# A change to a kernel

A Trainium2 kernel in raw Bass. Each change is traced through the code before it is run; then its result is given, and at the end why.

## The inputs

From the reference program:

~~~python
kernel_name = 'mk_recurrent_d2_jaxref_r4_5af280'
~~~

The reference program's inputs, by name, type and shape:

~~~text
L0_attn_x: float32 [2, 2048, 256]
L0_attn_W_Q: float32 [256, 256]
L0_attn_W_K: float32 [256, 256]
L0_attn_W_V: float32 [256, 256]
L0_attn_W_o: float32 [256, 256]
L0_ffn_centroids: float32 [8, 256]
L0_ffn_ln_g: float32 [8, 256]
L0_ffn_ln_b: float32 [8, 256]
L0_ffn_w1: float32 [8, 1024, 256]
L0_ffn_b1: float32 [8, 1024]
L0_ffn_w2: float32 [8, 256, 1024]
L0_ffn_b2: float32 [8, 256]
L1_attn_Wqkv: float32 [256, 768]
L1_attn_bqkv: float32 [768]
L1_attn_Wproj: float32 [256, 256]
L1_attn_bproj: float32 [256]
L1_ffn_norm_weight: float32 [256]
L1_ffn_gate_weight: bfloat16 [8, 256]
L1_ffn_gate_bias: bfloat16 [8]
L1_ffn_mlp1_weight: bfloat16 [8, 512, 256]
L1_ffn_mlp1_bias: bfloat16 [8, 512]
L1_ffn_mlp2_weight: bfloat16 [8, 256, 256]
L1_ffn_mlp2_bias: bfloat16 [8, 256]
~~~

## The kernel

This version passes the check below. Parts that the changes do not touch are left out, as marked.

~~~python
from contextlib import ExitStack
import numpy as np
import concourse.bass as bass
from concourse import mybir
F32 = mybir.dt.float32
BF16 = mybir.dt.bfloat16
I32 = mybir.dt.int32
U32 = mybir.dt.uint32
ALU = mybir.AluOpType
ACT = mybir.ActivationFunctionType
AX = mybir.AxisListType
P = 128
D = 256
KD = D // P
H = 16
DH = D // H
HG = 4
NG = H // HG
GW = HG * DH
S = 2048
NB = 2
TS = S // P
# ... lines 23 to 30 left out
CH = 512
CT = CH // P
NC = S // CH
NPART = 6
KR = NPART * DH
MR = 2
# ... lines 37 to 56 left out
class Core:
    def __init__(self, nc, stack):
        self.nc, self.stack, self.held = nc, stack, []
    def sb(self, name, shape, dt=F32, stack=None):
        return (stack or self.stack).enter_context(self.nc.sbuf_tensor(name, shape, dt))
    def ps(self, name, cols, dt=F32, stack=None):
        return (stack or self.stack).enter_context(self.nc.psum_tensor(name, [P, cols], dt))
    def sem(self, name):
        return self.stack.enter_context(self.nc.semaphore(name))
# ... lines 66 to 72 left out
    def dram(self, name, shape, dt=F32):
        return self.nc.dram_tensor(name, shape, dt).ap()
# ... lines 75 to 81 left out
    T.cst = core.sb("cst", [P, C_COLS])
    T.idb = core.sb("idb", [P, P], BF16)
    T.mqb = core.sb("mqb", [P, P], BF16)
    T.mkb = core.sb("mkb", [P, P], BF16)
    T.zero = core.sb("zero", [P, D])
    T.idf = T.cst[:, C_ID:C_ID + P]
# ... lines 88 to 102 left out
def row_stats(core, dve, X2, bs, mean, dif, var, stat, merged):
# ... lines 104 to 108 left out
    dve.tensor_tensor(dif[:, :], bs[:, :, 1], bs[:, :, 4], ALU.subtract).then_inc(merged, 1)
# ... lines 110 to 116 left out
def norm_project(core, T, L, x_dram, w_dram, X):
    nc = core.nc
    W3 = 3 * D
    with ExitStack() as st:
        sb = lambda n, s, d=F32: core.sb(f"a{L}_{n}", s, d, st)
        ps = lambda n, c, d=F32: core.ps(f"a{L}_{n}", c, d, st)
        sem = lambda n: core.phase_sem(f"a{L}_{n}")
# ... lines 124 to 155 left out
        if L:
# ... lines 157 to 163 left out
            passed = sem("passed")
# ... lines 165 to 170 left out
        with nc.Block() as block:
            @block.sync
            def _(sp):
                for q in range(4):
                    sp.dma_start(X[:, 8 * q:8 * q + 8, :], xd[:, 8 * q:8 * q + 8, :]).then_inc(x_in[q], 16)
# ... lines 176 to 195 left out
                for b in range(NB):
                    with sp.Fori(0, TS // 2) as i:
                        for u in range(2):
                            n = b * TS + 2 * i + u
                            dst = T.qkv[b * NG:b * NG + NG].rearrange("g p t c -> p g t c")[
                                :, :, bass.ds(2 * i + u, 1), :]
                            src = qs[u][:, :].rearrange("p (g t c) -> p g t c", g=NG, t=1)
                            if L == 0:
                                sp.wait_ge(left_act, n + 3)
                                sp.wait_ge(left_dve, n + 3)
                                sp.dma_start(dst, src).then_inc(out[u], 16)
                            else:
                                sp.wait_ge(biased, n + 3)
                                sp.dma_start(dst[:, :, :, 2 * GW:3 * GW],
                                             src[:, :, :, 2 * GW:3 * GW]).then_inc(out[u], 16)
                                sp.wait_ge(turned_even, n + 1)
                                sp.sem_inc(passed, 1)
                                sp.wait_ge(turned_odd, n + 3)
                                sp.sem_inc(passed, 1)
# ... lines 215 to 218 left out
                sp.dma_start(T.xn_dram.rearrange("(t p) d -> p t d", p=P), X[:, :, :]).then_inc(xn_out, 16)
# ... lines 220 to 349 left out
        sb = lambda n, s, d=F32: core.sb(f"n_{n}", s, d, st)
        sem = lambda n: core.phase_sem(f"n_{n}")
# ... lines 352 to 371 left out
def scores_of_layer1(core, T, X):
    nc = core.nc
    with ExitStack() as st:
        sb = lambda n, s, d=F32: core.sb(f"r_{n}", s, d, st)
        ps = lambda n, c, d=F32: core.ps(f"r_{n}", c, d, st)
        sem = lambda n: core.phase_sem(f"r_{n}")
# ... lines 378 to 399 left out
        scored = sem("scored")
# ... lines 401 to 405 left out
        with nc.Block() as block:
# ... lines 407 to 412 left out
            def _(dve):
# ... lines 414 to 423 left out
                with dve.Fori(0, NT // 2) as i:
# ... lines 425 to 429 left out
                    for u in range(2):
                        n = 2 * i + u
                        dve.wait_ge(scored, n + 3)
# ... lines 433 to 437 left out
            def _(act):
# ... lines 439 to 449 left out
                with act.Fori(0, NT // 2) as i:
                    for u in range(2):
                        n = 2 * i + u
                        act.wait_ge(transposed, n + 1)
                        act.wait_ge(scored, n + 1)
                        act.copy(nT[u][:, :], psT[u][:, 0:D]).then_inc(copied, 1)
            @block.tensor
            def _(pe):
                pe.sem_inc(scored, 2)
                pe.wait_ge(tab_in, 48)
                with pe.Fori(0, NT // 2) as i:
                    for u in range(2):
# ... lines 462 to 464 left out
                        for k in range(KD):
                            t = pe.transpose(psT[u][:, k * P:k * P + P], nf2[:, bass.ds(n * D + k * P, P)],
                                             T.idb[:, :])
                        t.then_inc(transposed, 1)
                    for u in range(2):
# ... lines 470 to 475 left out
                        m.then_inc(scored, 1)
        core.end_phase()
def route(core, T, L):
# ... lines 479 to 482 left out
    with ExitStack() as st:
        sb = lambda n, s, d=F32: core.sb(f"t{L}_{n}", s, d, st)
        ps = lambda n, c, d=F32: core.ps(f"t{L}_{n}", c, d, st)
        sem = lambda n: core.phase_sem(f"t{L}_{n}")
# ... lines 487 to 502 left out
        psR = ps("psR", 512)
        psS = ps("psS", 512)
        step = sem("step")
# ... lines 506 to 514 left out
        with nc.Block() as block:
            @block.vector
            def _(dve):
                done = [0]
                def then(ins):
                    done[0] += 1
                    ins.then_inc(step, 1)
                    dve.wait_ge(step, done[0])
                then(dve.tensor_copy(aff[:, :, :], T.aff[:, :, :]))
                for c in range(NCH):
                    ohc = oh[:, c * NT:(c + 1) * NT, :]
                    then(dve.tensor_reduce(mx[:, c, :], aff[:, :, :], AX.X, ALU.max))
                    then(dve.tensor_tensor(eq[:, :, :], aff[:, :, :], bc(mx[:, c, :], 2, NE), ALU.is_ge))
                    then(dve.tensor_tensor(eq[:, :, :], eq[:, :, :], bc(pick, 1, NT), ALU.mult))
                    then(dve.tensor_reduce(pk[:, :], eq[:, :, :], AX.X, ALU.max))
# ... lines 530 to 535 left out
                then(dve.tensor_copy(tot[:, :, :].rearrange("p t e -> p (t e)"), psS[:, 0:NV * NE]))
                src, sh, k = tot, 1, 0
                while sh < NV:
                    dst = run[k % 2]
                    dve.tensor_copy(dst[:, 0:sh, :], src[:, 0:sh, :])
                    then(dve.tensor_tensor(dst[:, sh:NV, :], src[:, sh:NV, :], src[:, 0:NV - sh, :], ALU.add))
                    src, sh, k = dst, 2 * sh, k + 1
                count = src[:, NV - 1, :]
                then(dve.tensor_tensor(over[:, :, :], bc(count, 2, NV), bc(k128, 1, NE), ALU.is_gt))
                then(dve.tensor_reduce(nt_e[:, :], over[:, :, :], AX.X, ALU.add))
                prev, sh, j = nt_e, 1, 0
                while sh < NE:
                    dst = cum[j % 2]
                    dve.tensor_copy(dst[:, 0:sh], prev[:, 0:sh])
                    then(dve.tensor_tensor(dst[:, sh:NE], prev[:, sh:NE], prev[:, 0:NE - sh], ALU.add))
                    prev, sh, j = dst, 2 * sh, j + 1
                then(dve.tensor_tensor(base[:, :], prev[:, :], nt_e[:, :], ALU.subtract))
                then(dve.tensor_scalar(base[:, :], base[:, :], float(P), None, ALU.mult))
                then(dve.tensor_tensor(past[:, :, :], bc(slot, 2, NE), bc(prev[:, :], 1, NS), ALU.is_ge))
                then(dve.tensor_reduce(eidf[:, :], past[:, :, :], AX.X, ALU.add))
                then(dve.tensor_scalar(eidf[:, :], eidf[:, :], float(NE - 1), None, ALU.min))
                dve.tensor_copy(T.eid[:, 0:NS], eidf[:, :])
                then(dve.tensor_tensor(where[:, :, :], src[:, :, :], tot[:, :, :], ALU.subtract))
# ... lines 559 to 563 left out
                then(dve.tensor_reduce(posf[:, :], where[:, :, :], AX.X, ALU.add))
# ... lines 565 to 567 left out
                else:
                    dve.tensor_tensor(ex[:, 0, :], mx[:, 1, :], mx[:, 0, :], ALU.subtract).then_inc(differ, 1)
# ... lines 570 to 574 left out
            def _(act):
                if L:
                    act.wait_ge(differ, 1)
                    act.activation(ex[:, 1, :], ex[:, 0, :], ACT.Exp).then_inc(expd, 1)
            @block.tensor
            def _(pe):
# ... lines 581 to 583 left out
                pe.matmul(psS[:, 0:NV * NE], T.cst[:, C_ONE:C_ONE + P], flat, start=True, stop=True)\
                    .then_inc(ranked, 1)
            @block.gpsimd
            def _(pool):
                pool.wait_ge(placed, 1)
                pool.wait_ge(T.cleared[L], 16)
                for v in range(NV):
                    rows = T.nf[:, v % NT, :] if L else T.X[:, v, :]
# ... lines 592 to 596 left out
def experts0(core, T):
    nc = core.nc
    with ExitStack() as st:
        sb = lambda n, s, d=F32: core.sb(f"e0_{n}", s, d, st)
        ps = lambda n, c, d=F32: core.ps(f"e0_{n}", c, d, st)
        sem = lambda n: core.phase_sem(f"e0_{n}")
# ... lines 603 to 611 left out
        psT = ps("psT", 512)
        psH = ps("psH", 1024)
        psG = ps("psG", 1024)
        psY = ps("psY", 512)
# ... lines 616 to 632 left out
        with nc.Block() as block:
# ... lines 634 to 679 left out
            def _(act):
# ... lines 681 to 683 left out
                def affine(u, s):
# ... lines 685 to 687 left out
                    for k in range(KD):
                        a = act.activation(xT[u][:, k, :], psT[:, k * P:k * P + P], ACT.Identity,
                                           scale=gbf[:, bass.ds(e * 4 + k, 1)],
# ... lines 691 to 750 left out
def experts1(core, T):
    nc = core.nc
    with ExitStack() as st:
        sb = lambda n, s, d=F32: core.sb(f"e1_{n}", s, d, st)
        ps = lambda n, c, d=F32: core.ps(f"e1_{n}", c, d, st)
        sem = lambda n: core.phase_sem(f"e1_{n}")
# ... lines 757 to 777 left out
        psX = [ps(f"psX{u}", 1024, BF16) for u in range(2)]
        psP = ps("psP", 1024)
        psA = ps("psA", 2048, BF16)
        psY = [ps(f"psY{u}", 512) for u in range(2)]
# ... lines 782 to 791 left out
        step = sem("step")
        split = sem("split")
# ... lines 794 to 801 left out
        pair_of = lambda ap, n: ap[n] if isinstance(n, int) else ap[bass.ds(n, 1)].rearrange("n p s d -> (n p) s d")
        def over_pairs(eng, lo, hi, body):
            with eng.Fori(0, (hi - lo) // 2) as q:
# ... lines 805 to 808 left out
        with nc.Block() as block:
# ... lines 810 to 832 left out
            def _(dve):
                dve.sem_inc(clipped, 1)
                pair = psP[:, :].rearrange("p (s f) -> p s f", s=2)
                def activate(n, u):
                    def then(ins, k):
                        ins.then_inc(step, 1)
                        dve.wait_ge(step, 5 * n + k)
# ... lines 840 to 849 left out
                    then(dve.tensor_tensor(r2[:, :, :], r1[:, :, :], parts[u][:, 0], ALU.subtract), 4)
                    then(dve.tensor_scalar(parts[u][:, 1], r2[:, :, :], 0.0, None, ALU.add), 5)
                    dve.tensor_tensor(parts[u][:, 2], r2[:, :, :], parts[u][:, 1], ALU.subtract)\
                        .then_inc(split, 1)
                over_pairs(dve, 0, NP, activate)
            @block.scalar
            def _(act):
# ... lines 857 to 865 left out
                def sigmoid(n):
                    act.wait_ge(g_ready, n + 1)
                    act.activation(sg[:, :, :], g[:, :, :], ACT.Sigmoid, scale=1.702).then_inc(sig_ready, 1)
# ... lines 869 to 899 left out
            def _(pe):
# ... lines 901 to 906 left out
                expert = lambda s: pe.value_load(T.eid[0:1, s:s + 1] if isinstance(s, int) else
                                                 T.eid[0:1, bass.ds(s, 1)], min_val=0, max_val=NE - 1)
                def turn_x(n, u):
                    pe.wait_ge(x_in[u], uses(n, u) + 16)
                    pe.wait_ge(xT_ready, n + 1)
                    for s in range(2):
                        for k in range(KD):
                            c = (s * KD + k) * P
                            t = pe.transpose(psX[u][:, c:c + P], xs[u][:, s, k * P:k * P + P], T.idb[:, :])
# ... lines 916 to 927 left out
                def turn_a(n, u):
                    pe.wait_ge(split, n + 1)
                    pe.wait_ge(aT_ready, n + 1)
                    for s in range(2):
                        for a in range(NPT):
                            for k in range(KF):
                                c = s * 1024 + a * F1 + k * P
                                t = pe.transpose(psA[:, c:c + P], parts[u][:, a, s, k * P:k * P + P], T.idb[:, :])
                    t.then_inc(a_turned, 1)
                def layer2(n, u):
# ... lines 938 to 940 left out
                    for s, e in enumerate(es):
                        dst = psY[u][:, s * D:s * D + D]
                        for a in range(NPT):
                            for k in range(KF):
                                c = a * F1 + k * P
                                pe.matmul(dst, aT[:, s, c:c + P], w2f[:, bass.ds(e * (KF * D) + k * D, D)],
                                          start=(a == 0 and k == 0), stop=False)
                        m = pe.matmul(dst, row[:, :], b2h[:, bass.ds(e * D, D)], start=False, stop=True)
# ... lines 949 to 965 left out
def gate(core, T, L):
    nc = core.nc
    with ExitStack() as st:
        sb = lambda n, s, d=F32: core.sb(f"g{L}_{n}", s, d, st)
        sem = lambda n: core.phase_sem(f"g{L}_{n}")
        R = 4
# ... lines 972 to 974 left out
        va = [sb(f"va{u}", [P, D]) for u in range(R)]
# ... lines 976 to 986 left out
        step = sem("step")
# ... lines 988 to 992 left out
        with nc.Block() as block:
# ... lines 994 to 1022 left out
            def _(dve):
                done = [0]
                def then(ins):
                    done[0] += 1
                    ins.then_inc(step, 1)
                    dve.wait_ge(step, done[0])
# ... lines 1029 to 1032 left out
                for t in range(NT):
# ... lines 1034 to 1039 left out
                    if L == 0:
                        then(dve.tensor_tensor(va[u][:, :], xn[u][:, :], ya[u][:, :], ALU.add))
                        then(dve.tensor_scalar(vb[u][:, :], xn[u][:, :], be[:, t:t + 1], None, ALU.mult))
                        dve.scalar_tensor_tensor(fo[u][:, :], va[u][:, :], al[:, t:t + 1], vb[u][:, :],
                                                 ALU.mult, ALU.add).then_inc(mixed, 1)
                    else:
                        then(dve.tensor_scalar(va[u][:, :], yb[u][:, :], T.top[:, 1, t:t + 1], None, ALU.mult))
                        dve.tensor_copy(hb[u][:, 1, :], xn[u][:, :])
                        then(dve.scalar_tensor_tensor(hb[u][:, 0, :], ya[u][:, :], T.top[:, 0, t:t + 1],
                                                      va[u][:, :], ALU.mult, ALU.add))
# ... lines 1050 to 1062 left out
def combine(core, T, L, O, x_dram, w_dram, out_dram):
    nc = core.nc
    with ExitStack() as st:
        sb = lambda n, s, d=F32: core.sb(f"c{L}_{n}", s, d, st)
        ps = lambda n, c, d=F32: core.ps(f"c{L}_{n}", c, d, st)
        sem = lambda n: core.phase_sem(f"c{L}_{n}")
# ... lines 1069 to 1077 left out
        psT = [ps(f"psT{u}", 512) for u in range(2)]
        psS = [ps(f"psS{u}", 512) for u in range(2)]
        passed = sem("passed")
        w_in = sem("w_in")
        xg_in = [sem(f"xg_in{u}") for u in range(2)]
        staged = sem("staged")
# ... lines 1084 to 1094 left out
        with nc.Block() as block:
# ... lines 1096 to 1111 left out
            def _(pool):
                for b in range(NB):
                    with pool.Fori(0, TS // 2) as i:
                        for u in range(2):
                            n = b * TS + 2 * i + u
                            pool.wait_ge(turned, n + 1)
                            pool.sem_inc(passed, 1)
                            src = O[:, b * NG:(b + 1) * NG, :, :].rearrange("p g t c -> p g (t c)")[
                                :, :, bass.ds((2 * i + u) * GW, GW)]
                            pool.tensor_copy(os_[u][:, :].rearrange("p (g c) -> p g c", g=NG), src)\
                                .then_inc(staged, 1)
            @block.tensor
            def _(pe):
# ... lines 1125 to 1127 left out
                with pe.Fori(0, NT // 2) as i:
                    for u in range(2):
                        n = 2 * i + u
                        pe.wait_ge(staged, n + 1)
# ... lines 1132 to 1135 left out
                    for u in range(2):
# ... lines 1137 to 1139 left out
                        for k in range(KD):
                            m = pe.matmul(psS[u][:, 0:D], oT[u][:, k * P:k * P + P], w[:, k, :],
# ... lines 1142 to 1144 left out
            def _(dve):
# ... lines 1146 to 1149 left out
                with dve.Fori(0, NT // 2) as i:
                    for u in range(2):
# ... lines 1152 to 1154 left out
                        if L:
                            dve.tensor_tensor(s0[u][:, :], psS[u][:, 0:D], bias[:, :], ALU.add)\
# ... lines 1157 to 1161 left out
                        else:
                            dve.tensor_tensor(s1[u][:, :], psS[u][:, 0:D], g[u][:, :], ALU.mult)\
# ... lines 1164 to 1168 left out
            def _(act):
                act.sem_inc(oT_ready, 2)
                with act.Fori(0, NT // 2) as i:
                    for u in range(2):
                        n = 2 * i + u
                        act.wait_ge(turned, n + 3)
                        act.wait_ge(product, n + 1)
                        act.copy(oT[u][:, :], psT[u][:, 0:D]).then_inc(oT_ready, 1)
                    for u in range(2):
                        n = 2 * i + u
                        act.wait_ge(added, n + 3)
# ... lines 1180 to 1194 stand in the diff
    return CT * c * (c + 1) // 2 + j
def maxima_steps(which, lo, hi):
    out = []
    for n in range(lo, hi):
        out.append(("max", which) + (n,) + PIECES[n])
        if n + 1 == chunk_end(PIECES[n][0]):
            out.append(("negate", which, PIECES[n][0]))
    return out
def attention_plan(kind):
    turns = [("turn", 1, b % 2, b // 2 % HG, b // (2 * HG)) for b in range(4 * HG)]
    if kind == "first":
        out = list(turns)
        for s in maxima_steps(1, 0, AHEAD):
# ... lines 1208 to 1211 left out
    scores = [("score", 0, c, j, h) for c in range(NC) for j in range(CT * (c + 1)) for h in range(HG)]
    tiles = [min(CT, CT * (s[2] + 1) - s[3]) for s in scores]
    at = [sum(tiles[:n]) for n in range(NSCORE + 1)]
    beside = [[] for _ in scores]
    def spread(steps, lo, hi):
        weight = [piece_tiles(*s[3:]) if s[0] == "max" else 0 if s[0] == "negate" else 1 for s in steps]
        total, gone = sum(weight), 0
        for s, w in zip(steps, weight):
            where = lo + (hi - lo) * gone / total
            slot = max(n for n in range(NSCORE) if at[n] <= where)
# ... lines 1222 to 1226 left out
    spread(maxima_steps(0, AHEAD, NPIECE), 0, HG * 70)
    if kind != "tail":
        spread(turns, HG * 3, HG * 64)
        spread(maxima_steps(1, 0, AHEAD), HG * 71, HG * 133)
    plan = []
    for n, s in enumerate(scores):
        _, _, c, j, h = s
        plan.append(s)
        plan += beside[n]
        if h == HG - 1:
            if j:
                plan.append(("value", 0, c, j - 1))
                if j == 2 and (c or kind != "head"):
                    plan.append(("finish", 0, c - 1) if c else ("finish", -1, NC - 1))
            elif c:
                plan += [("value", 0, c - 1, CT * c - 1), ("take", 0, c - 1)]
            elif kind != "head":
                plan += [("value", -1, NC - 1, CT * NC - 1), ("take", -1, NC - 1)]
    if kind == "tail":
        plan += [("value", 0, NC - 1, CT * NC - 1), ("take", 0, NC - 1), ("finish", 0, NC - 1)]
# ... lines 1247 to 1258 left out
def attention(core, T, L, O):
    nc = core.nc
    first, head, body, tail = (Plan(k) for k in ("first", "head", "body", "tail"))
    with ExitStack() as st:
        sb = lambda n, s, d=F32: core.sb(f"s{L}_{n}", s, d, st)
        ps = lambda n, c, d=F32: core.ps(f"s{L}_{n}", c, d, st)
        sem = lambda n: core.phase_sem(f"s{L}_{n}")
        raw = [sb(f"raw{u}", [P, TS, 3 * GW]) for u in range(2)]
        rest = sb("rest", [P, TS, GW])
        qst = sb("qst", [P, TS, HG, NPART, DH], BF16)
        kst = sb("kst", [P, TS, HG, KR + MR], BF16)
# ... lines 1270 to 1284 stand in the diff
        loaded = [sem(f"loaded{u}") for u in range(2)]
        pad_ok = sem("pad_ok")
        passed = sem("passed")
        split = sem("split")
        parts_ready = sem("parts_ready")
        staged = sem("staged")
        stacks_used = sem("stacks_used")
        bank_full = sem("bank_full")
# ... lines 1293 to 1299 stand in the diff
        valued = sem("valued")
        taken = sem("taken")
        rcp_ok = sem("rcp_ok")
        O2 = O[:, :, :, :].rearrange("p n t c -> p (n t c)")
        qd = T.qkv.rearrange("n p t c -> n p (t c)")
        def segments(eng, emit):
            emit(first, -1, 1, 0, None)
            emit(head, 0, 0, first.bank, first)
            base = first.bank + head.bank
            with eng.Fori(0, NU // 2 - 1) as i:
                emit(body, 2 * i + 1, 1, 2 * body.bank * i + base, head)
                emit(body, 2 * i + 2, 0, 2 * body.bank * i + base + body.bank, body)
            emit(tail, NU - 1, 1, base + (NU - 2) * body.bank, body)
        def lifted(plan, before, c, bank0):
            if ("lift", 0, c) in plan.last_use:
                return bank0 + plan.last_use["lift", 0, c] + 2
            return bank0 - (before.bank - before.last_use["lift", 1, c]) + 2
        for c in range(NC):
            key = ("lift", 1, c)
            if key in head.last_use:
# ... lines 1320 to 1325 stand in the diff
                for m in range(2):
                    sp.wait_ge(staged, m + 1)
                    sp.dma_start(raw[m][:, :, :].rearrange("p t c -> p (t c)"), qd[m]).then_inc(loaded[m], 16)
                with sp.Fori(1, NU // 2) as i:
                    for u in range(2):
                        m = 2 * i + u
                        sp.wait_ge(staged, m + 1)
                        sp.dma_start(raw[u][:, :, :].rearrange("p t c -> p (t c)"),
                                     qd[bass.ds(m, 1)].rearrange("n p c -> (n p) c")).then_inc(loaded[u], 16)
            @block.gpsimd
            def _(pool):
                pool.sem_inc(staged, 2)
                for u in range(2):
                    pool.memset(va[u][:, :, :, DH:32], 0.0).then_inc(pad_ok, 1)
                pool.memset(kst[:, :, :, KR:KR + MR], 1.0).then_inc(pad_ok, 1)
                pool.wait_ge(pad_ok, 3)
                for u in range(2):
                    pool.memset(va[u][:, :, :, DH:DH + 1], 1.0).then_inc(pad_ok, 1)
                pool.wait_ge(pad_ok, 5)
                def stage(i):
                    for u in range(2):
                        m = 2 * i + u
# ... lines 1348 to 1378 stand in the diff
                        pool.sem_inc(passed, 1)
                        pool.tensor_copy(va[u][:, :, :, 0:DH],
                                         raw[u][:, :, 2 * GW:3 * GW].rearrange("p t (h d) -> p t h d", h=HG))\
                            .then_inc(staged, 1)
                stage(0)
                with pool.Fori(1, NU // 2) as i:
                    stage(i)
            @block.tensor
# ... lines 1387 to 1392 stand in the diff
                        par = (u + which) % 2
                        m = n + which
                        if kind == "turn":
                            _, _, isk, h, lo = step
                            if (isk, h, lo) == (0, 0, 0):
                                pe.wait_ge(parts_ready, m + 1)
                            pe.wait_ge(bank_free, bank0 + bank + 1)
                            rows = KR + MR if isk else KR
                            for t in range(8):
                                src = kst[:, 8 * lo + t, h, :] if isk else \
                                    qst[:, 8 * lo + t, h, :, :].rearrange("p s d -> p (s d)")
                                x = pe.transpose(psXb[0:rows, t * P:t * P + P], src, T.idb[:, :])
                            x.then_inc(bank_full, 1)
                            if bank == plan.last_use["turn"]:
# ... lines 1407 to 1426 stand in the diff
                            _, _, c, pair = step
                            if pair == 0:
                                pe.wait_ge(max_split, NC * m + c + 1)
                            pe.wait_ge(bank_free, bank0 + bank + 1)
                            for hh in range(2):
                                for i4 in range(CT):
                                    x = pe.transpose(psXb[KR:KR + MR, hh * CH + i4 * P:hh * CH + i4 * P + P],
                                                     nmp[:, i4, 2 * pair + hh, :], T.idb[:, :])
# ... lines 1435 to 1457 stand in the diff
                                    pe.wait_ge(staged, m + 3)
# ... lines 1459 to 1465 stand in the diff
                            _, _, c = step
                            pe.wait_ge(taken, NC * m + c + 2)
                            pe.wait_ge(bank_free, bank0 + bank + 1)
                            for i4 in range(CT):
                                x = pe.transpose(psX[:, i4 * P:i4 * P + P], osb[:, i4 * P:i4 * P + P], T.idf)
                            x.then_inc(bank_full, 1)
                segments(pe, emit)
            @block.scalar
            def _(act):
                act.sem_inc(exped, 2)
                def emit(plan, n, u, bank0, before):
                    for step, bank in plan.steps:
                        kind, which = step[0], step[1]
                        par = (u + which) % 2
                        m = n + which
                        if kind == "turn":
                            _, _, isk, h, lo = step
                            act.wait_ge(bank_full, bank0 + bank + 1)
                            rows = KR + MR if isk else KR
                            dst = kT[par] if isk else qT[par]
                            act.copy(dst[0:rows, h, lo * 1024:lo * 1024 + 1024], psXb[0:rows, 0:1024])\
# ... lines 1487 to 1529 stand in the diff
                            _, _, c, pair = step
                            dve.wait_ge(bank_full, bank0 + bank + 1)
                            dve.tensor_copy(qT[par][KR:KR + MR, 2 * pair:2 * pair + 2, c * CH:c * CH + CH],
                                            psXb[KR:KR + MR, :].rearrange("p (h q) -> p h q", h=2))\
                                .then_inc(bank_free, 1)
                        elif kind == "take":
                            _, _, c = step
                            dve.wait_ge(valued, NGROUP * m + group_number(c, CT * (c + 1)) + 2)
                            dve.tensor_copy(osb[:, :], psV[:, :]).then_inc(taken, 1)
                        elif kind == "finish":
                            _, _, c = step
                            dve.wait_ge(bank_full, bank0 + bank + 1)
                            view = psX[:, :].rearrange("p (t h w) -> p t h w", t=CT, h=HG)
                            dve.reciprocal(rcp[:, :, :], view[:, :, :, DH]).then_inc(rcp_ok, 1)
                            dve.wait_ge(rcp_ok, NC * m + c + 1)
                            dst = O2[:, bass.ds(m * (TS * GW) + c * CT * GW, CT * GW)]
                            dve.tensor_tensor(dst.rearrange("p (t h d) -> p t h d", t=CT, h=HG),
                                              view[:, :, :, 0:DH], bc(rcp[:, :, :], 3, DH), ALU.mult)\
# ... lines 1548 to 1550 left out
def build(nc, ins, out):
    with ExitStack() as stack:
        core = Core(nc, stack)
        class T:
            pass
        T.cst_dram, T.cos_dram, T.sin_dram = ins["cst"], ins["cos"], ins["sin"]
        T.cent_dram, T.w1_dram, T.w2_dram = ins["cent"], ins["w1"], ins["w2"]
        T.gb0_dram, T.b1_dram, T.b2_dram = ins["gb0"], ins["b1"], ins["b2"]
        T.bqkv_dram, T.bproj_dram = ins["bqkv"], ins["bproj"]
        T.nw_dram, T.gw_dram, T.gb_dram = ins["nw"], ins["gw"], ins["gb"]
        T.m1_dram, T.m2_dram, T.mb1_dram, T.mb2_dram = ins["m1"], ins["m2"], ins["mb1"], ins["mb2"]
        T.qkv = core.dram("qkv", [NU, P, TS, 3 * GW])
        T.xn_dram = core.dram("xn", [NT * P, D])
        T.gate_dram = core.dram("gatev", [NT * P, D])
        x1_dram = core.dram("x1", [NT * P, D])
        T.sorted_dram = [core.dram("sorted0", [(SLOT0 + 2) * P, D]), core.dram("sorted1", [(SLOT1 + 2) * P, D], BF16)]
        T.result_dram = [core.dram("result0", [SLOT0 * P, D]), core.dram("result1", [SLOT1 * P, D])]
        load_constants(core, T)
        T.w1_in = core.sem("w1_in")
        T.w2_in = core.sem("w2_in")
        T.cleared = [core.sem("cleared0"), core.sem("cleared1")]
        T.aff = core.sb("aff", [P, NT, NE])
        T.pos = core.sb("pos", [P, 2 * NT], U32)
        T.eid = core.sb("eid", [P, SLOT1 + 2], I32)
        T.top = core.sb("top", [P, 2, NT])
# ... lines 1576 to 1582 left out
        with ExitStack() as st:
            T.w1 = core.sb("w1", [P, NE, KD, F0], F32, st)
            T.w2 = core.sb("w2", [P, NE, F0 // P, D], F32, st)
            with ExitStack() as sx:
                T.X = core.sb("X0", [P, NT, D], F32, sx)
                norm_project(core, T, 0, ins["x"], ins["wqkv0"], T.X)
                norm_again(core, T.X)
# ... lines 1590 to 1592 left out
        with ExitStack() as st:
            O = core.sb("O0", [P, NU, TS, GW], F32, st)
            attention(core, T, 0, O)
            combine(core, T, 0, O, ins["x"], ins["wo0"], x1_dram)
        with ExitStack() as st:
            T.X = core.sb("X1", [P, NT, D], F32, st)
            T.nf = core.sb("nf", [P, NT, D], BF16, st)
            norm_project(core, T, 1, x1_dram, ins["wqkv1"], T.X)
            scores_of_layer1(core, T, T.X)
# ... lines 1602 to 1604 left out
        with ExitStack() as st:
            O = core.sb("O1", [P, NU, TS, GW], F32, st)
            attention(core, T, 1, O)
            combine(core, T, 1, O, x1_dram, ins["wo1"], out)
def kernel(**inputs):
# ... lines 1610 to 1614 left out
    def grouped(q, k, v):
        parts = [_np.reshape(m, m.shape[:-1] + (NG, GW)) for m in (q, k, v)]
# ... lines 1617 to 1647 left out
    feed, ins = {}, {}
    for name, v in arrays.items():
        v = _np.ascontiguousarray(v)
        feed["in_" + name] = v
        ins[name] = nc.dram_tensor("in_" + name, v.shape, _mybir.dt.from_np(v.dtype), kind="ExternalInput").ap()
    out = nc.dram_tensor("out", (NT * P, D), _mybir.dt.from_np(_np.dtype("float32")), kind="ExternalOutput").ap()
    build(nc, ins, out)
    r = _run(nc, [feed], core_ids=[0])
    return r.results[0]["out"].reshape(NB, S, D)
~~~

## The check

Each version is built for the chip and then run in the instruction-level simulator with its race detector on. The run must end, and the outputs must be finite and agree with the reference within bounds. A version can fail by a data race, a semaphore race, a deadlock, NaN or inf, wrong values, a read of memory that it has not written, or a refusal by the build. The simulator fills memory that was never written with NaN and refuses most reads of bytes that still belong to an earlier tile.

## Change 1, to the kernel above

~~~diff
--- before.py
+++ after.py
@@ -1180,15 +1180,14 @@
                         act.dma_start(tile(od, n), r[u][:, :]).then_inc(out[u], 16)
         core.end_phase()
 def unit_maxima():
-    return [(c, i4, h, hf) for c in range(NC) for i4 in range(CT) for h in range(HG)
-            for hf in range(2 if CT * c + i4 >= 8 else 1)]
-def piece_tiles(c, i4, h, hf):
-    return min(8, CT * c + i4 + 1 - 8 * hf)
+    return [(c, i4, h, kc) for c in range(NC) for i4 in range(CT) for h in range(HG) for kc in range(c + 1)]
+def piece_tiles(c, i4, h, kc):
+    return min(CT, CT * (c - kc) + i4 + 1)
 PIECES = unit_maxima()
 NPIECE = len(PIECES)
 NSCORE = sum(CT * (c + 1) * HG for c in range(NC))
 NGROUP = NSCORE // HG
-AHEAD = [n for n in range(NPIECE) if sum(piece_tiles(*p) for p in PIECES[:n]) >= HG * 58][0] // 2 * 2
+AHEAD = [n for n in range(NPIECE) if sum(piece_tiles(*p) for p in PIECES[:n]) >= HG * 58][0]
 def chunk_end(c):
     return sum(p[0] <= c for p in PIECES)
 def group_number(c, j):
@@ -1270,15 +1269,15 @@
         va = [sb(f"va{u}", [P, TS, HG, 32]) for u in range(2)]
         qT = [sb(f"qT{u}", [P, HG, S], BF16) for u in range(2)]
         kT = [sb(f"kT{u}", [P, HG, S], BF16) for u in range(2)]
-        NPB = 8
-        pr = [sb(f"pr{i}", [P, CH]) for i in range(NPB)]
-        half = sb("half", [P, CT, HG, 2])
+        NPB = 4
+        pr = [sb(f"pr{i}", [P, 2, CH]) for i in range(NPB)]
+        piece = sb("piece", [P, CT, HG, NC])
         nm = sb("nm", [P, CT, HG])
         nmp = sb("nmp", [P, CT, HG, MR], BF16)
         osb = sb("osb", [P, CH])
         rcp = sb("rcp", [P, CT, HG])
-        psM = [ps(f"psM{i}", 1024) for i in range(2)]
-        psS = [ps(f"psS{i}", CH) for i in range(2)]
+        psM = [ps(f"psM{i}", CH) for i in range(2)]
+        psS = [ps(f"psS{i}", 2 * CH) for i in range(2)]
         psV = ps("psV", CH)
         psX = ps("psX", 512)
         psXb = psX[:, :].bitcast(BF16)
@@ -1293,7 +1292,7 @@
         bank_free = sem("bank_free")
         rowscores = sem("rowscores")
         reduced = sem("reduced")
-        half_ok = sem("half_ok")
+        row_max = sem("row_max")
         max_split = sem("max_split")
         scored = sem("scored")
         exped = sem("exped")
@@ -1320,6 +1319,33 @@
                 assert head.bank - head.last_use[key] == body.bank - body.last_use[key]
         def first_col(c, j):
             return max(0, j - CT * c) * P
+        def split_unit(eng, u, m, passed=None):
+            q = raw[u][:, :, 0:GW].rearrange("p t (h d) -> p t h d", h=HG)
+            k = raw[u][:, :, GW:2 * GW].rearrange("p t (h d) -> p t h d", h=HG)
+            r = rest[:, :, :].rearrange("p t (h d) -> p t h d", h=HG)
+            Q = lambda s: qst[:, :, :, s, :]
+            K = lambda s: kst[:, :, :, s * DH:(s + 1) * DH]
+            done = [0]
+            def then(ins):
+                done[0] += 1
+                ins.then_inc(split, 1)
+                eng.wait_ge(split, 8 * m + done[0])
+                if passed is not None:
+                    eng.sem_inc(passed, 1)
+            then(eng.tensor_copy(Q(0), q))
+            eng.tensor_copy(Q(1), Q(0))
+            eng.tensor_copy(Q(3), Q(0))
+            then(eng.tensor_tensor(r, q, Q(0), ALU.subtract))
+            then(eng.tensor_copy(Q(2), r))
+            eng.tensor_copy(Q(4), Q(2))
+            then(eng.tensor_tensor(Q(5), r, Q(2), ALU.subtract))
+            then(eng.tensor_copy(K(0), k))
+            eng.tensor_copy(K(2), K(0))
+            eng.tensor_copy(K(5), K(0))
+            then(eng.tensor_tensor(r, k, K(0), ALU.subtract))
+            then(eng.tensor_copy(K(1), r))
+            eng.tensor_copy(K(4), K(1))
+            then(eng.tensor_tensor(K(3), r, K(1), ALU.subtract))
         with nc.Block() as block:
             @block.sync
             def _(sp):
@@ -1348,31 +1374,13 @@
                         pool.wait_ge(loaded[u], 16 * i + 16)
                         pool.wait_ge(stacks_used, m + 1)
                         pool.sem_inc(passed, 1)
-                        q = raw[u][:, :, 0:GW].rearrange("p t (h d) -> p t h d", h=HG)
-                        k = raw[u][:, :, GW:2 * GW].rearrange("p t (h d) -> p t h d", h=HG)
-                        r = rest[:, :, :].rearrange("p t (h d) -> p t h d", h=HG)
-                        Q = lambda s: qst[:, :, :, s, :]
-                        K = lambda s: kst[:, :, :, s * DH:(s + 1) * DH]
-                        done = [0]
-                        def then(ins):
-                            done[0] += 1
-                            ins.then_inc(split, 1)
-                            pool.wait_ge(split, 8 * m + done[0])
-                            pool.sem_inc(passed, 1)
-                        then(pool.tensor_copy(Q(0), q))
-                        pool.tensor_copy(Q(1), Q(0))
-                        pool.tensor_copy(Q(3), Q(0))
-                        then(pool.tensor_tensor(r, q, Q(0), ALU.subtract))
-                        then(pool.tensor_copy(Q(2), r))
-                        pool.tensor_copy(Q(4), Q(2))
-                        then(pool.tensor_tensor(Q(5), r, Q(2), ALU.subtract))
-                        then(pool.tensor_copy(K(0), k))
-                        pool.tensor_copy(K(2), K(0))
-                        pool.tensor_copy(K(5), K(0))
-                        then(pool.tensor_tensor(r, k, K(0), ALU.subtract))
-                        then(pool.tensor_copy(K(1), r))
-                        pool.tensor_copy(K(4), K(1))
-                        then(pool.tensor_tensor(K(3), r, K(1), ALU.subtract))
+                        if isinstance(i, int) and u == 0:
+                            pool.wait_ge(parts_ready, 1)
+                            pool.tensor_copy(va[u][:, :, :, 0:DH],
+                                             raw[u][:, :, 2 * GW:3 * GW].rearrange("p t (h d) -> p t h d", h=HG))\
+                                .then_inc(staged, 1)
+                            continue
+                        split_unit(pool, u, m, passed)
                         pool.sem_inc(parts_ready, 1)
                         free = 2 if isinstance(i, int) else NGROUP * (2 * (i - 1) + u + 1) + 2
                         pool.wait_ge(valued, free)
@@ -1387,6 +1395,7 @@
             def _(pe):
                 pe.sem_inc(stacks_used, 1)
                 pe.sem_inc(valued, 2)
+                pe.wait_ge(pad_ok, 5)
                 def emit(plan, n, u, bank0, before):
                     for step, bank in plan.steps:
                         kind, which = step[0], step[1]
@@ -1407,20 +1416,16 @@
                                 pe.wait_ge(bank_full, bank0 + bank + 1)
                                 pe.sem_inc(stacks_used, 1)
                         elif kind == "max":
-                            _, _, k, c, i4, h, hf = step
+                            _, _, k, c, i4, h, kc = step
                             if which and k == 0:
                                 pe.wait_ge(bank_free, bank0 + plan.last_use["turn"] + 2)
                             pe.wait_ge(reduced, NPIECE * m + k + 1)
                             i = CT * c + i4
-                            end = P * (i + 1)
-                            k0, k1 = 1024 * hf, min(1024 * hf + 1024, end)
-                            dst = psM[k % 2]
-                            for a in range(k0, k1, 512):
-                                z = min(a + 512, k1)
-                                x = pe.matmul(dst[:, a - k0:z - k0], qT[par][0:KR, h, i * P:i * P + P],
-                                              kT[par][0:KR, h, a:z], start=True, stop=(z < end))
-                            if k1 == end:
-                                x = pe.matmul(dst[:, end - P - k0:end - k0], T.idb[:, :], T.mqb[:, :],
+                            w = P * piece_tiles(c, i4, h, kc)
+                            x = pe.matmul(psM[k % 2][:, 0:w], qT[par][0:KR, h, i * P:i * P + P],
+                                          kT[par][0:KR, h, kc * CH:kc * CH + w], start=True, stop=(kc < c))
+                            if kc == c:
+                                x = pe.matmul(psM[k % 2][:, w - P:w], T.idb[:, :], T.mqb[:, :],
                                               start=False, stop=True)
                             x.then_inc(rowscores, 1)
                         elif kind == "lift":
@@ -1435,23 +1440,26 @@
                             x.then_inc(bank_full, 1)
                         elif kind == "score":
                             _, _, c, j, h = step
-                            k = HG * group_number(c, j) + h
+                            k = HG // 2 * group_number(c, j) + h // 2
                             if j == 0 and h == 0:
                                 pe.wait_ge(bank_free, lifted(plan, before, c, bank0))
-                            pe.wait_ge(exped, NSCORE * m + k + 1)
+                            if h % 2 == 0:
+                                pe.wait_ge(exped, NSCORE // 2 * m + k + 1)
+                            dst = psS[k % 2][:, h % 2 * CH:h % 2 * CH + CH]
                             a = first_col(c, j)
                             diag = j >= CT * c
-                            x = pe.matmul(psS[k % 2][:, a:CH], kT[par][0:KR + MR, h, j * P:j * P + P],
+                            x = pe.matmul(dst[:, a:CH], kT[par][0:KR + MR, h, j * P:j * P + P],
                                           qT[par][0:KR + MR, h, c * CH + a:c * CH + CH],
                                           start=True, stop=not diag)
                             if diag:
-                                x = pe.matmul(psS[k % 2][:, a:a + P], T.idb[:, :], T.mkb[:, :],
+                                x = pe.matmul(dst[:, a:a + P], T.idb[:, :], T.mkb[:, :],
                                               start=False, stop=True)
-                            x.then_inc(scored, 1)
+                            if h % 2:
+                                x.then_inc(scored, 1)
                         elif kind == "value":
                             _, _, c, j = step
                             g = group_number(c, j)
-                            pe.wait_ge(exped, NSCORE * m + HG * g + HG + 2)
+                            pe.wait_ge(exped, NSCORE // 2 * m + HG // 2 * (g + 1) + 2)
                             if j == 0:
                                 pe.wait_ge(taken, NC * m + c + 1)
                                 if c == 0:
@@ -1459,7 +1467,7 @@
                             a = first_col(c, j)
                             for h in range(HG):
                                 x = pe.matmul(psV[32 * h:32 * h + 32, a:CH], va[par][:, j, h, :],
-                                              pr[(HG * g + h) % NPB][:, a:CH],
+                                              pr[(HG // 2 * g + h // 2) % NPB][:, h % 2, a:CH],
                                               start=(j == 0), stop=(j == CT * c + CT - 1))
                             x.then_inc(valued, 1)
                         elif kind == "finish":
@@ -1487,43 +1495,46 @@
                                 .then_inc(bank_free, 1)
                         elif kind == "score":
                             _, _, c, j, h = step
+                            if h % 2 == 0:
+                                continue
                             g = group_number(c, j)
-                            k = HG * g + h
+                            k = HG // 2 * g + h // 2
                             a = first_col(c, j)
-                            act.wait_ge(scored, NSCORE * m + k + 1)
-                            if h == 0:
+                            act.wait_ge(scored, NSCORE // 2 * m + k + 1)
+                            if h == 1:
                                 act.wait_ge(valued, NGROUP * m + g + 1)
-                            act.activation(pr[k % NPB][:, a:CH], psS[k % 2][:, a:CH], ACT.Exp,
-                                           scale=float(DH) ** -0.5).then_inc(exped, 1)
+                            act.activation(pr[k % NPB][:, :, a:CH],
+                                           psS[k % 2][:, :].rearrange("p (h q) -> p h q", h=2)[:, :, a:CH],
+                                           ACT.Exp, scale=float(DH) ** -0.5).then_inc(exped, 1)
                 segments(act, emit)
             @block.vector
             def _(dve):
                 dve.sem_inc(bank_free, 1)
                 dve.sem_inc(reduced, 2)
                 dve.sem_inc(taken, 1)
+                dve.wait_ge(loaded[0], 16)
+                split_unit(dve, 0, 0)
+                dve.sem_inc(parts_ready, 1)
                 def emit(plan, n, u, bank0, before):
                     for step, bank in plan.steps:
                         kind, which = step[0], step[1]
                         par = (u + which) % 2
                         m = n + which
                         if kind == "max":
-                            _, _, k, c, i4, h, hf = step
+                            _, _, k, c, i4, h, kc = step
                             dve.wait_ge(rowscores, NPIECE * m + k + 1)
-                            w = P * piece_tiles(c, i4, h, hf)
-                            dve.tensor_reduce(half[:, i4, h, hf:hf + 1], psM[k % 2][:, 0:w], AX.X, ALU.max,
+                            w = P * piece_tiles(c, i4, h, kc)
+                            dve.tensor_reduce(piece[:, i4, h, kc:kc + 1], psM[k % 2][:, 0:w], AX.X, ALU.max,
                                               negate=True).then_inc(reduced, 1)
                         elif kind == "negate":
                             _, _, c = step
                             g = NC * m + c
                             dve.wait_ge(reduced, NPIECE * m + chunk_end(c) + 2)
-                            if c >= 2:
-                                dve.tensor_tensor(nm[:, :, :], half[:, :, :, 0], half[:, :, :, 1], ALU.min)\
-                                    .then_inc(half_ok, 1)
-                            else:
-                                dve.tensor_copy(nm[:, :, :], half[:, :, :, 0]).then_inc(half_ok, 1)
-                            dve.wait_ge(half_ok, 2 * g + 1)
-                            dve.tensor_copy(nmp[:, :, :, 0], nm[:, :, :]).then_inc(half_ok, 1)
-                            dve.wait_ge(half_ok, 2 * g + 2)
+                            dve.tensor_reduce(nm[:, :, :], piece[:, :, :, 0:c + 1], AX.X, ALU.min)\
+                                .then_inc(row_max, 1)
+                            dve.wait_ge(row_max, 2 * g + 1)
+                            dve.tensor_copy(nmp[:, :, :, 0], nm[:, :, :]).then_inc(row_max, 1)
+                            dve.wait_ge(row_max, 2 * g + 2)
                             dve.tensor_tensor(nmp[:, :, :, 1], nm[:, :, :], nmp[:, :, :, 0], ALU.subtract)\
                                 .then_inc(max_split, 1)
                         elif kind == "lift":
~~~

### Trace

1. The diff, hunk by hunk.
 - `unit_maxima`, `piece_tiles` and `AHEAD`: row maxima come in 512-column pieces indexed by `kc`.
 - Buffers: `pr` becomes 4 pairs, `half` becomes `piece`, `psM` shrinks and `psS` grows.
 - Semaphore `half_ok` becomes `row_max`.
 - `split_unit` is shared. Vector splits unit 0, and Pool does the others; `split` and `parts_ready` gain a second incrementer.
 - Pool skips the split for unit 0 and waits on `parts_ready`.
 - Tensor waits `pad_ok` 5, computes `max` per chunk, writes scores as pairs, and reads values from pairs.
 - Scalar runs one exp per pair. Vector reduces `piece` into `nm`.

2. Space. PSUM before: `psM` 2x2 banks, `psS` 2x1, `psV` 1, `psX` 1, which is 8. After: 2x1, 2x2, 1, 1, again 8. In SBUF `pr` is 8x2048 = 16384 bytes before and 4x4096 = 16384 after. `piece` takes 4·4·4·4 = 256 bytes against 128, so growth is 128 bytes and needs no total.

3. Pieces. For chunk c there are 16(c+1), so NPIECE = 16·10 = 160. `piece_tiles` for kc < c gives min(4, at least 5) = 4, so w = 512; for kc = c it gives i4+1. The row c=2, i4=1 gives 4+4+2 = 10 tiles, equal to CT·c+i4+1. The first matmul covers columns 0:w with `stop=(kc < c)`; for kc = c the mask lands on w-P:w, the last tile. For c=0, i4=0, w is 128 and the mask covers it all. Each output fits one bank.

4. Is `psM[k % 2]` protected? Tensor waits `reduced >= 160m+k+1`, and Vector starts it at 2, so 160m+k-1 reductions must be done, which includes the piece two back. 160 is even, so slot parity carries over units. The removed `// 2 * 2` on AHEAD: tiles before c=2 are 40+104 = 144, then 36 and 40 give 220, one head at i4=2 gives 231, and one more piece gives 235 >= 232. AHEAD = 48+24+3+1 = 76, inside a head. Does that break anything? `piece[:, i4, h, kc:kc+1]` has its own column per piece of a chunk, and `k` is global within the unit, so the cut is harmless.

5. Maxima and negation. `negate` waits `reduced >= 160m+chunk_end(c)+2`, with chunk ends 16, 48, 96, 160, so every column 0:c+1 of the chunk is complete. The reduce with `ALU.min` over negated maxima yields the negated row maximum, and unwritten columns past c stay outside the slice. `row_max` gets 2 increments per chunk, and the waits at 2g+1 and 2g+2 match. The next chunk's writes to `piece` follow those waits, so they follow the read.

6. Do the shifted steps still meet their deadlines? The remaining 544-235 = 309 tiles spread over 0..280. Chunk 2 ends 77 tiles in, near position 70, before score c=2 at 144. Chunk 3 ends by 280, before score c=3 at 312. Next-unit maxima start at 284, after the turns end at 256. Placement of lifts is in left-out lines. The printed assertion compares distances from plan end in `head` and `body`, whose late parts differ in nothing printed; only the early `finish` differs.

7. Score pairs. Pair index k = 2g + h//2, with 80 pairs per unit. At h=0 and h=2 Tensor waits `exped >= 80m+k+1`; Scalar starts it at 2, so pair k-2 must be done, the previous user of `psS[k % 2]`. For g=0 the first two pairs pass at once. h=0 writes bank 0 of the pair and h=1 bank 1, each with its own `start=True`, so neither clears the other's written bits. Only the odd matmul increments `scored`. Is the even one covered? The Trainium skill's page "TensorE: Matmul & The Clock Gate" states that matmuls complete in program order, so it is. Scalar waits 80m+k+1, matching one increment per pair. Its read crosses two banks; "Advanced Engine Details and Errata" of the Trainium skill says TRN2 can read several PSUM banks in one instruction, and 1024 columns is below Scalar's range.

8. `pr` reuse. Four slots hold two groups. At h=1 Scalar waits `valued >= 40m+g+1` with 2 preset, so values through group g-2 are done, and those held the slots of group g. The h=3 pair is covered by the same wait. `value` waits `exped >= 80m+2(g+1)+2`, meaning both pairs of group g are complete. It reads slot (2g+h//2)%4, half h%2, columns a:CH, which Scalar wrote with the same a. 80 mod 4 is 0, so slots agree across units.

9. Can pairing deadlock? Scores of group g need exp of pairs up to 2g-1; those need values through g-3, emitted after the scores of g-2. Exp of group g needs value g-2, emitted after the scores of g-1. Every wait points backward.

10. Vector split of unit 0. It waits `loaded[0] >= 16`, then eight `then` calls raise `split` to 8. Writes of `Q(0)`, `r`, `Q(2)`, `K(0)` and `K(1)` each have a wait before their readers. The copies without an increment stand before an incrementing instruction on strict FIFO Vector, and the last, `K(4)`, stands before the eighth. The sources are the same SBUF tensors at partition 0, legal for Vector.

11. Could `split` or `parts_ready` be met by either engine? Vector raises `parts_ready` to 1 only after `split` 8. Pool passes `parts_ready` 1 before its own first increment of `split`, for which it waits 9..16, and of `parts_ready`. Tensor's wait at 1 can be met only by Vector, its wait at 2 only by Pool afterwards. `rest` passes from Vector to Pool under the same edge.

12. What left with the Pool split of unit 0? Pool's memset of the ones in `kst[..., KR:KR+MR]` used to be ordered through Pool's `parts_ready`. Vector now raises it without knowing of the memset. Tensor's new `pad_ok >= 5` wait precedes any transpose and covers all five memsets. Vector's own writes end at column KR, disjoint. The skipped `valued` wait is free at first use of `va[0]`. `raw[0]` reload waits `staged` 3, raised by Pool's copy after Vector finished, so it cannot overwrite Vector's source. Pool's unit 1 split still waits `stacks_used` 2.

13. No fault emerges from the printed lines. The riskiest access is Tensor's read of the ones columns of `kst` after Vector's `parts_ready`, closed by `pe.wait_ge(pad_ok, 5)`. Next is the double incrementing of `split`, closed by `pool.wait_ge(parts_ready, 1)`. The residual doubt lies in the left-out plan lines. The version is expected to pass.

Verdict before the run: it passes the check (chance of passing: 87 in 100).

### Result

The version passed the check.

## Why change 1 passed

A near version failed with a data race:

~~~text
RaceCondition: Single-core race (core 0)
WRITE(s0_raw0) without proper synchronization with prior op READ(s0_raw0) which is Pool instruction #75, but this WRITE is only synchronized with Pool instructions through #74. The current op is SDMA packets on HWDGE queue of SP (qSPDynamicHW) engines 0,1,2,3,4,5,6,7,8,9,10,11,12,13,14,15 (#207 on engine 0).
Prior Instruction I-2193 :  PL TensorCopy out=[dt.float32@s0_va0_set:[[2048, 128], [32, 64], [1, 16]]] in=[dt.float32@s0_raw0_set+128:[[3072, 128], [192, 16], [1, 64]]] 
[cut]
~~~

From that version to this one:

~~~diff
--- before.py
+++ after.py
@@ -1376,8 +1376,8 @@
                         pool.sem_inc(passed, 1)
                         if isinstance(i, int) and u == 0:
+                            pool.wait_ge(parts_ready, 1)
                             pool.tensor_copy(va[u][:, :, :, 0:DH],
-                                             raw[u][:, :, 2 * GW:3 * GW].rearrange("p t (h d) -> p t h d", h=HG))
-                            pool.wait_ge(parts_ready, 1)
-                            pool.sem_inc(staged, 1)
+                                             raw[u][:, :, 2 * GW:3 * GW].rearrange("p t (h d) -> p t h d", h=HG))\
+                                .then_inc(staged, 1)
                             continue
                         split_unit(pool, u, m, passed)
~~~

The easiest place to break is the release of `raw[0]`. Unit 0 is now read by two engines. Vector splits q and k and raises `parts_ready`, while Pool copies v into `va[0]`. SP reloads `raw[0]` for m = 2 after `sp.wait_ge(staged, m + 1)`, value 3. `staged` starts at 2, so the third increment must mean that both readers are done.

Here `pool.wait_ge(parts_ready, 1)` precedes the copy, and `.then_inc(staged, 1)` sits on the copy itself. Its completion therefore vouches for both Pool's read and Vector's earlier ones.

The near version had a bare `tensor_copy`, then the wait, then `pool.sem_inc(staged, 1)`. Vector's completion says nothing about Pool's copy, and the separate increment does not wait for it. The message names this pair: the SP DMA's WRITE of `s0_raw0` against the copy I-2193, Pool instruction #75, with synchronization only through #74.

The deciding rule comes from the message and from the Trainium skill's page "PSUM — Partial Sum Buffer": a sequencer increment with no covering wait or drain before it is no completion signal, so here it belongs on the producing engine instruction. Tensor's `value` step waits on `staged` too, so its read of `va[0]` relies on the same increment.

Pool's ones in `kst`, no longer covered by the first `parts_ready`, are ordered by `pe.wait_ge(pad_ok, 5)`.

On a chip. No chip run of this version is shown, and a pass in the simulator leaves that open.

The trace in hindsight. The forecast was right. Step 12 decided it: "`raw[0]` reload waits `staged` 3, raised by Pool's copy after Vector finished", which is the ordering that the near version lost. Step 13 ranked the `kst` ones and `split` above it.

Step 6 is false in "only the early `finish` differs": for `kind != "head"` the printed plan also adds `("value", -1, NC - 1, CT * NC - 1)` and `("take", -1, NC - 1)`. Step 7's "For g=0 the first two pairs pass at once" holds only for unit 0; in a later unit the first pair waits for 80m-1 finished exps. The other recounts hold: 160 pieces, AHEAD 76, 235 tiles, 80 pairs and 40 groups per unit.

Step 6 also rested on left-out plan lines for lift placement and bank numbering. The pass settles that the assertion holds and that the plan finishes in the simulator.

To carry over. When one engine takes over part of another's work on a shared buffer and one increment releases the buffer, check that this increment proves the last read complete, as one attached to the last reader's own instruction does, and that its engine first waits for the other engine.
